# A change to a kernel

A Trainium2 kernel in raw Bass. Each change is traced through the code before it is run; then its result is given, and at the end why.

## The reference

~~~python
import numpy as np
import jax
import jax.numpy as jnp
def _softmax(x, axis=-1):
    return jax.nn.softmax(x, axis=axis)
def _gelu(x):
    return jax.nn.gelu(x, approximate=True)
def _silu(x):
    return jax.nn.silu(x)
def _sigmoid(x):
    return jax.nn.sigmoid(x)
def _layernorm(x, axis=-1, eps=1e-05):
    m = jnp.mean(x, axis=axis, keepdims=True)
    v = jnp.var(x, axis=axis, keepdims=True)
    return (x - m) / jnp.sqrt(v + eps)
def _scatter_add(tgt, idx, src, axis=0):
    return tgt.at[idx].add(src)
def _segment_sum(src, seg, n):
    return jax.ops.segment_sum(src, seg, n)
kernel_name = 'mk_macaron_d1_jaxref_r8_279c5a'
def setup_inputs(seed: int=0):
    np.random.seed(seed)
    _w = jnp.asarray
    def _L0_attn_setup():
        import jax, jax.numpy as jnp
        import numpy as np
        B, S, D = (1, 512, 128)
        H, KV, WIN = (8, 2, 32)
        HD = D // H
        FP16_MIN = -65504.0
        key = jax.random.key(seed)
        ks = jax.random.split(key, 10)
        sc = 0.02
        return {'x': jax.random.normal(ks[0], (B, S, D), dtype=jnp.float32), 'sink_bias': jnp.float32(0.0), 'Wq': jax.random.normal(ks[1], (H * HD, D), dtype=jnp.float32) * sc, 'bq': jnp.zeros((H * HD,), dtype=jnp.float32), 'Wk': jax.random.normal(ks[2], (KV * HD, D), dtype=jnp.float32) * sc, 'bk': jnp.zeros((KV * HD,), dtype=jnp.float32), 'Wv': jax.random.normal(ks[3], (KV * HD, D), dtype=jnp.float32) * sc, 'bv': jnp.zeros((KV * HD,), dtype=jnp.float32), 'Wo': jax.random.normal(ks[4], (D, H * HD), dtype=jnp.float32) * sc, 'bo': jnp.zeros((D,), dtype=jnp.float32)}
    _L0_attn_in = _L0_attn_setup()
    def _L0_ffn_setup():
        import jax, jax.numpy as jnp
        import numpy as np
        TOP_K = 2
        key = jax.random.key(seed)
        ks = jax.random.split(key, 6)
        B, S, H, F, E = (4, 256, 128, 512, 8)
        x = jax.random.normal(ks[0], (B, S, H), dtype=jnp.float32)
        gate_w = jax.random.normal(ks[1], (E, H), dtype=jnp.float32) * 0.02
        W1 = jax.random.normal(ks[2], (E, H, F), dtype=jnp.float32) * (1.0 / np.sqrt(H))
        b1 = jnp.zeros((E, F), dtype=jnp.float32)
        W2 = jax.random.normal(ks[3], (E, F, H), dtype=jnp.float32) * (1.0 / np.sqrt(F))
        b2 = jnp.zeros((E, H), dtype=jnp.float32)
        sW1 = jax.random.normal(ks[4], (H, F), dtype=jnp.float32) * (1.0 / np.sqrt(H))
        sb1 = jnp.zeros((F,), dtype=jnp.float32)
        sW2 = jax.random.normal(ks[5], (F, H), dtype=jnp.float32) * (1.0 / np.sqrt(F))
        sb2 = jnp.zeros((H,), dtype=jnp.float32)
        return {'x': x, 'gate_w': gate_w, 'W1': W1, 'b1': b1, 'W2': W2, 'b2': b2, 'sW1': sW1, 'sb1': sb1, 'sW2': sW2, 'sb2': sb2}
    _L0_ffn_in = _L0_ffn_setup()
    _d = {'L0_attn_x': _L0_attn_in['x'], 'L0_attn_sink_bias': _L0_attn_in['sink_bias'], 'L0_attn_Wq': _L0_attn_in['Wq'], 'L0_attn_bq': _L0_attn_in['bq'], 'L0_attn_Wk': _L0_attn_in['Wk'], 'L0_attn_bk': _L0_attn_in['bk'], 'L0_attn_Wv': _L0_attn_in['Wv'], 'L0_attn_bv': _L0_attn_in['bv'], 'L0_attn_Wo': _L0_attn_in['Wo'], 'L0_attn_bo': _L0_attn_in['bo'], 'L0_ffn_gate_w': _L0_ffn_in['gate_w'], 'L0_ffn_W1': _L0_ffn_in['W1'], 'L0_ffn_b1': _L0_ffn_in['b1'], 'L0_ffn_W2': _L0_ffn_in['W2'], 'L0_ffn_b2': _L0_ffn_in['b2'], 'L0_ffn_sW1': _L0_ffn_in['sW1'], 'L0_ffn_sb1': _L0_ffn_in['sb1'], 'L0_ffn_sW2': _L0_ffn_in['sW2'], 'L0_ffn_sb2': _L0_ffn_in['sb2']}
    _x0 = _d['L0_attn_x']
    _d['L0_attn_x'] = jax.random.normal(jax.random.fold_in(jax.random.key(seed), 1), (4, 512, 128), dtype=_x0.dtype)
    del _x0
    return _d
def reference(L0_attn_x, L0_attn_sink_bias, L0_attn_Wq, L0_attn_bq, L0_attn_Wk, L0_attn_bk, L0_attn_Wv, L0_attn_bv, L0_attn_Wo, L0_attn_bo, L0_ffn_gate_w, L0_ffn_W1, L0_ffn_b1, L0_ffn_W2, L0_ffn_b2, L0_ffn_sW1, L0_ffn_sb1, L0_ffn_sW2, L0_ffn_sb2):
    def _L0_attn_ref(x, sink_bias, Wq, bq, Wk, bk, Wv, bv, Wo, bo):
        import jax, jax.numpy as jnp
        import numpy as np
        B, S, D = (1, 512, 128)
        H, KV, WIN = (8, 2, 32)
        HD = D // H
        FP16_MIN = -65504.0
        b, s, d = x.shape
        q = (x @ Wq.T + bq).reshape(b, s, H, HD).transpose(0, 2, 1, 3)
        k = (x @ Wk.T + bk).reshape(b, s, KV, HD).transpose(0, 2, 1, 3)
        v = (x @ Wv.T + bv).reshape(b, s, KV, HD).transpose(0, 2, 1, 3)
        k = jnp.repeat(k, H // KV, axis=1)
        v = jnp.repeat(v, H // KV, axis=1)
        scores = jnp.einsum('bhqd,bhkd->bhqk', q, k) / jnp.sqrt(jnp.float32(HD))
        i = jnp.arange(s)[:, None]
        j = jnp.arange(s)[None, :]
        mask = (j <= i) & (j > i - WIN)
        scores = jnp.where(mask, scores, FP16_MIN)
        m = jnp.maximum(scores.max(axis=-1, keepdims=True), sink_bias)
        e = jnp.exp(scores - m)
        sink = jnp.exp(sink_bias - m)
        attn = e / (e.sum(axis=-1, keepdims=True) + sink)
        out = jnp.einsum('bhqk,bhkd->bhqd', attn, v)
        out = out.transpose(0, 2, 1, 3).reshape(b, s, H * HD)
        return out @ Wo.T + bo
    def _L0_ffn_ref(x, gate_w, W1, b1, W2, b2, sW1, sb1, sW2, sb2):
        import jax, jax.numpy as jnp
        import numpy as np
        TOP_K = 2
        B, S, H = x.shape
        E = gate_w.shape[0]
        x_flat = x.reshape(-1, H)
        logits = x_flat @ gate_w.T
        probs = jax.nn.softmax(logits.astype(jnp.float32), axis=-1)
        top_w, sel = jax.lax.top_k(probs, TOP_K)
        top_w = top_w / jnp.sum(top_w, axis=-1, keepdims=True)
        combine = jnp.sum(jax.nn.one_hot(sel, E, dtype=top_w.dtype) * top_w[..., None], axis=1)
        combine = combine.astype(x.dtype)
        h = jax.nn.gelu(jnp.einsum('th,ehf->tef', x_flat, W1) + b1[None], approximate=False)
        y = jnp.einsum('tef,efh->teh', h, W2) + b2[None]
        out = jnp.einsum('teh,te->th', y, combine)
        sh = jax.nn.gelu(x_flat @ sW1 + sb1, approximate=False)
        out = out + sh @ sW2 + sb2
        return out.reshape(B, S, H)
    x = L0_attn_x
    x = x + 0.5 * _L0_ffn_ref(_layernorm(x, axis=-1), L0_ffn_gate_w, L0_ffn_W1, L0_ffn_b1, L0_ffn_W2, L0_ffn_b2, L0_ffn_sW1, L0_ffn_sb1, L0_ffn_sW2, L0_ffn_sb2)
    x = x + _L0_attn_ref(_layernorm(x, axis=-1), L0_attn_sink_bias, L0_attn_Wq, L0_attn_bq, L0_attn_Wk, L0_attn_bk, L0_attn_Wv, L0_attn_bv, L0_attn_Wo, L0_attn_bo)
    x = x + 0.5 * _L0_ffn_ref(_layernorm(x, axis=-1), L0_ffn_gate_w, L0_ffn_W1, L0_ffn_b1, L0_ffn_W2, L0_ffn_b2, L0_ffn_sW1, L0_ffn_sb1, L0_ffn_sW2, L0_ffn_sb2)
    return x
_drawn_inputs = setup_inputs
def setup_inputs(seed=0):
    import zlib
    import numpy as np
    out = dict(_drawn_inputs(seed))
    spreads = {'L0_attn_bq': (0.0, 0.8),
     'L0_attn_bk': (0.0, 0.8),
     'L0_attn_bv': (0.0, 0.1),
     'L0_attn_bo': (0.0, 0.1),
     'L0_ffn_b1': (0.0, 0.1),
     'L0_ffn_b2': (0.0, 0.1),
     'L0_ffn_sb1': (0.0, 0.1),
     'L0_ffn_sb2': (0.0, 0.1)}
    factors = {'L0_attn_Wq': 8.0, 'L0_attn_Wk': 8.0, 'L0_attn_Wv': 2.994}
    for name, (base, spread) in spreads.items():
        noise = np.random.default_rng([zlib.crc32(name.encode()), seed]).standard_normal(out[name].shape)
        drawn = base * np.exp(spread * noise) if base else spread * noise
        out[name] = jnp.asarray(drawn.astype(out[name].dtype))
    for name, factor in factors.items():
        out[name] = (out[name] * factor).astype(out[name].dtype)
    return out
~~~

## The kernel

This version passes the check below. Parts that the changes do not touch are left out, as marked.

~~~python
from collections import namedtuple
from contextlib import ExitStack
import concourse.bass as bass
from concourse import mybir
ALU = mybir.AluOpType
ACT = mybir.ActivationFunctionType
AX = mybir.AxisListType
F32 = mybir.dt.float32
F16 = mybir.dt.float16
BF16 = mybir.dt.bfloat16
I32 = mybir.dt.int32
P = 128
WS = 64.0
# ... lines 14 to 16 left out
HT = 8
# ... lines 18 to 23 left out
UNITS = [u for part in ORDER for u in units_of(*part)]
# ... lines 25 to 28 left out
ROUTED = [u for u, unit in enumerate(UNITS) if unit.routed]
Y_USES = [(unit.ph, unit.routed, unit.i) for unit in UNITS if unit.routed or unit.c == 0]
Y_USE = [Y_USES.index((unit.ph, unit.routed, unit.i)) for unit in UNITS]
# ... lines 32 to 51 left out
    for h, base in enumerate((B0, B1)):
# ... lines 53 to 84 left out
MB = 4
# ... lines 86 to 99 left out
def macaron_kernel(nc, x_in, sink_in, wq_in, bq_in, wk_in, bk_in, wv_in, bv_in, wo_in, bo_in,
                   gate_in, w1_in, b1_in, w2_in, b2_in, sw1_in, sb1_in, sw2_in, sb2_in, out):
    NBLK, BT, D = x_in.shape
    E, _, F = w1_in.shape
    NE = E + 1
    SHARED = E
    TT = BT // P
    FC = F // P
# ... lines 108 to 114 left out
    WIN = 32
    STRIPS = BT // WIN
    HS = STRIPS // 2
# ... lines 118 to 120 left out
    assert D == P and NT == 2 * HT and RT == 2 * HTOK // P + E - 1 and TT == 4 and FC == 4
    with ExitStack() as ctx:
        def sb(name, shape, dt=F32):
            return ctx.enter_context(nc.sbuf_tensor(name, shape, dt))
        def sem(name):
            return ctx.enter_context(nc.semaphore(name))
        xr = [nc.dram_tensor(f"xr{ph}", (HTOK, 2 * D), F16).ap() for ph in range(4)]
# ... lines 128 to 130 left out
        m = ctx.enter_context(nc.psum_tensor("m", [P, MB, BT], F32))
        x = sb("x", [P, NT, D])
        stage = sb("stage", [P, NE * F])
        w1_raw = stage[:, :].rearrange("p (e f) -> p e f", f=F)
# ... lines 135 to 148 stand in the diff
        XR, XT, HB, YR = 8, 3, 4, 8
        xg = sb("xg", [P, XR, 2 * D], F16)
        xgt = sb("xgt", [P, XT, 2, 2, P], F16)
        h32 = sb("h32", [P, HB, BT])
# ... lines 153 to 159 stand in the diff
        gate_hi, gate_lo = sb("gate_hi", [P, E], F16), sb("gate_lo", [P, E], F16)
        lg = sb("lg", [P, HT, E])
        pair, before = sb("pair", [P, HT, E, E]), sb("before", [P, E, E])
        rank, chosen = sb("rank", [P, HT, E]), sb("chosen", [P, 2, HT, E])
        sel16 = sb("sel16", [P, HT, E], F16)
        tri, c128i, c128 = sb("tri", [P, E, E]), sb("c128i", [P, RT], I32), sb("c128", [P, RT])
        kk, tiles, based = sb("kk", [P, E, E]), sb("tiles", [P, E]), sb("based", [P, E, E])
        base, ends = sb("base", [P, E]), sb("ends", [P, E])
# ... lines 168 to 170 left out
        at_lane = sb("at_lane", [P, 2 * HT, P], F16)
        at_tile = sb("at_tile", [P, 2 * HT, RT])
        told = sb("told", [P, 2 * HT, 3, RT], F16)
# ... lines 174 to 183 left out
        aw_hi, aw_lo = sb("aw_hi", [P, AW], F16), sb("aw_lo", [P, AW], F16)
# ... lines 185 to 188 left out
        xa_hi, xa_lo = sb("xa_hi", [P, 2, WIN + BT], F16), sb("xa_lo", [P, 2, WIN + BT], F16)
        xres = sb("xres", [P, 2, TT, D])
        q32, k32 = sb("q32", [P, BT]), sb("k32", [P, BT])
        q_hi, q_lo = sb("q_hi", [P, BT], F16), sb("q_lo", [P, BT], F16)
        k_hi, k_lo = sb("k_hi", [P, 2, WIN + BT], F16), sb("k_lo", [P, 2, WIN + BT], F16)
# ... lines 194 to 203 left out
        stats, mv = sb("stats", [P, 2, TT, 6]), sb("mv", [P, 2, TT, 2])
        ve, rstd, nmr, xn = sb("ve", [P, 2, TT]), sb("rstd", [P, 2, TT]), sb("nmr", [P, 2, TT]), sb("xn", [P, 2, TT, D])
        x_loaded = [sem(f"x_loaded{b}") for b in range(NBLK)]
        w1_loaded = [sem(f"w1_loaded{e}") for e in range(NE)]
# ... lines 208 to 214 stand in the diff
        m_ready, m_done = sem("m_ready"), [sem(f"m_done{k}") for k in range(MB)]
        z_ready, gelu_done, unit_done = sem("z_ready"), sem("gelu_done"), sem("unit_done")
        y_used = [sem("y_used0"), sem("y_used1")]
        w1_copied = [sem(f"w1_copied{k}") for k in range(WR)]
        n_stats, n_aggr, n_var, n_rstd, n_nmr, n_xn = (
            sem(n) for n in ("n_stats", "n_aggr", "n_var", "n_rstd", "n_nmr", "n_xn"))
        pre_hi_done, pre_lo_done = sem("pre_hi_done"), sem("pre_lo_done")
        rows_stored = [sem(f"rows_stored{ph}") for ph in range(4)]
        router = [sem(f"router{ph}") for ph in range(4)]
        sel_ready, told_ready, rows_known, te_ready, th_ready = (
            sem(n) for n in ("sel_ready", "told_ready", "rows_known", "te_ready", "th_ready"))
        gap_ready, s_ready = sem("gap_ready"), sem("s_ready")
        gathered = [sem(f"gathered{k}") for k in range(XR)]
        returned = [sem(f"returned{k}") for k in range(YR)]
        yc_loaded = [sem("yc_loaded0"), sem("yc_loaded1")]
        comb_step, combined = sem("comb_step"), sem("combined")
        xa_hi_done, q_hi_done, q_split, q_ready = sem("xa_hi_done"), sem("q_hi_done"), sem("q_split"), sem("q_ready")
        v_ready, mx_done, mxs_done = sem("v_ready"), sem("mx_done"), sem("mxs_done")
        p_ready, exp_done = sem("p_ready"), sem("exp_done")
        den_done, rden_done, ot_ready = sem("den_done"), sem("rden_done"), sem("ot_ready")
        xres_done, stored = sem("xres_done"), sem("stored")
        def bank(k):
# ... lines 237 to 242 stand in the diff
            if k >= MB:
                moved(pe, k - MB)
        def result_out(eng, u):
            eng.wait_ge(y_used[Y_USE[u] % 2], Y_USE[u] // 2 + 1)
        def landed(eng, r):
            eng.wait_ge(returned[r % YR], 16 * (r // YR + 1))
        def tiles_of(b):
            return slice(TT * b, TT * (b + 1))
        def norm_no(kind, b):
            return NORMS.index((kind, b))
        NORMS = [("pre", 0), ("pre", 1)] + [("pre" if s[0] == "stats" else "att", s[1]) for s in in_order(
            {s: at for s, at in DVE_AT.items() if s[0] in ("stats", "att_stats")})]
        def strided(ap, offset, dims):
            return bass.AP(ap.tensor, offset, dims)
# ... lines 257 to 259 left out
        def _(sp):
            def load_x(b):
                sp.dma_start(x[:, tiles_of(b)], x_in[b].rearrange("(t p) d -> p t d", p=P)).then_inc(x_loaded[b], 16)
            def load_w(e):
                sp.dma_start(w1_raw[:, e], sw1_in if e == SHARED else w1_in[e]).then_inc(w1_loaded[e], 16)
                src = sw2_in if e == SHARED else w2_in[e]
                sp.dma_start(w2[:, e], src.rearrange("(c p) h -> p c h", p=P)).then_inc(w2_loaded[e], 16)
            def load_attention():
                sp.dma_start(wq_raw[:, :], wq_in).then_inc(aw_loaded, 16)
                for g in range(G):
                    r = g * HG * HD
                    sp.dma_start(wk_raw[r:r + HG * HD, :], strided(wk_in, g * HD * D, [[0, HG], [D, HD], [1, D]]))\
                        .then_inc(aw_loaded, 16)
                    sp.dma_start(bk[r:r + HG * HD, :], strided(bk_in, g * HD, [[0, HG], [1, HD], [1, 1]]))\
                        .then_inc(aw_loaded, 16)
                sp.dma_start(wv_raw[:, :], wv_in).then_inc(aw_loaded, 16)
                sp.dma_start(wo_raw[:, :], wo_in).then_inc(aw_loaded, 16)
                sp.dma_start(bq[:, :], bq_in.rearrange("(p a) -> p a", a=1)).then_inc(aw_loaded, 16)
                sp.dma_start(bv[:, :], strided(bv_in, 0, [[0, P], [1, KVD]])).then_inc(aw_loaded, 16)
                sp.dma_start(bo[:, :], strided(bo_in, 0, [[0, P], [1, D]])).then_inc(aw_loaded, 16)
                sp.dma_start(sink[:, :], strided(sink_in, 0, [[0, P], [1, 1]])).then_inc(aw_loaded, 16)
            def store_rows(ph):
                for j in range(2):
                    sp.wait_ge(pre_lo_done, 2 * ph + j + 1)
                    rows = slice(j * TT * P, (j + 1) * TT * P)
                    sp.dma_start(xr[ph][rows].rearrange("(t p) r -> p t r", p=P), xs[ph % 2][:, TT * j:TT * (j + 1)])\
                        .then_inc(rows_stored[ph], 16)
            def copy_weights(r):
                ph, _, i, _ = UNITS[ROUTED[r]]
                if i == 0:
# ... lines 290 to 301 stand in the diff
                    landed(sp, r)
                if ph > 0:
                    sp.wait_ge(combined, 2 * ph)
                for j in range(2):
                    rows = slice(j * TT * P * 2, (j + 1) * TT * P * 2)
                    sp.dma_start(yc[:, TT * j:TT * (j + 1)],
                                 yd[ph][rows].rearrange("(t p k) d -> p t k d", p=P, k=2)).then_inc(yc_loaded[j], 16)
            def store(b):
                sp.wait_ge(combined, 4 + b + 1)
                sp.dma_start(out[b].rearrange("(t p) d -> p t d", p=P), x[:, tiles_of(b)]).then_inc(stored, 16)
            def extras(n):
                for stage in in_order(SP_AT):
# ... lines 314 to 316 left out
                    if name == "rows":
# ... lines 318 to 326 left out
            load_w(SHARED)
# ... lines 328 to 331 left out
            for n in range(-1, NU + LAG):
                extras(n)
                for r, u in enumerate(ROUTED):
# ... lines 335 to 339 left out
            sp.wait_ge(stored, 16 * NBLK)
        @block.gpsimd
        def _(pool):
# ... lines 343 to 346 left out
            def gather(r):
                ph, _, i, _ = UNITS[ROUTED[r]]
# ... lines 349 to 351 left out
                if r >= XR:
                    old = UNITS[ROUTED[r - XR]]
                    pool.wait_ge(m_ready, USE[("xtr", old.ph, old.i // 2)] + 1)
                pool.indirect_dma_start(
                    out=xg[:, r % XR, :], out_offset=None, in_=xr[ph],
                    in_offset=bass.IndirectOffsetOnAxis(ap=from_row[:, ph, i:i + 1], axis=0)).then_inc(gathered[r % XR], 16)
            def give_back(r):
                ph, _, i, _ = UNITS[ROUTED[r]]
                result_out(pool, ROUTED[r])
                pool.indirect_dma_start(
                    out=yd[ph], out_offset=bass.IndirectOffsetOnAxis(ap=to_row[:, ph, i:i + 1], axis=0),
# ... lines 363 to 367 left out
            def extras(n):
                for stage in in_order(POOL_AT):
                    if int(POOL_AT[stage] // 1) != n:
                        continue
                    name, arg = stage[0], stage[1:]
                    if name == "pow":
                        inv_std("pre", *arg)
                    if name == "att_pow":
# ... lines 376 to 382 stand in the diff
            pool.affine_select(out=ident[:, :], in_=ident[:, :], compare_op=ALU.not_equal, fill=1.0,
                               base=0, pattern=[[-1, P]], channel_multiplier=1).then_inc(made, 1)
            pool.memset(upper16[:, :], 1.0)
            pool.memset(before[:, :, :], 0.0)
            pool.memset(tri[:, :, :], 128.0).then_inc(made, 1)
            pool.iota(coli[:, :], [[1, P]], base=0, channel_multiplier=0)
            pool.iota(c128i[:, :], [[P, RT]], base=0, channel_multiplier=0)
            pool.iota(padi[:, :], [[-P, RT]], base=-2 * HTOK, channel_multiplier=-1)
            pool.iota(rowi[:, 0:1], [[0, 1]], base=0, channel_multiplier=1)
            pool.iota(id_i[:, 0, :].rearrange("p (k t) -> p k t", t=HT), [[1, 2], [2 * P, HT]], base=0,
                      channel_multiplier=2)
            pool.iota(id_i[:, 1, :].rearrange("p (k t) -> p k t", t=HT), [[0, 2], [P, HT]], base=0,
                      channel_multiplier=1).then_inc(rows_made, 1)
            inv_std("pre", 0)
            inv_std("pre", 1)
            pool.wait_ge(made, 3)
            pool.affine_select(out=before[:, :, :], in_=before[:, :, :], compare_op=ALU.is_gt, fill=1.2e-38,
                               base=0, pattern=[[1, E], [-1, E]], channel_multiplier=0).then_inc(made, 1)
            pool.affine_select(out=upper16[:, :], in_=upper16[:, :], compare_op=ALU.is_gt, fill=0.0,
                               base=0, pattern=[[1, P]], channel_multiplier=-1)
            pool.affine_select(out=tri[:, :, :], in_=tri[:, :, :], compare_op=ALU.is_gt, fill=0.0,
                               base=0, pattern=[[1, E], [-1, E]], channel_multiplier=0)
# ... lines 405 to 417 stand in the diff
                    if u + LAG + 1 == n:
                        give_back(r)
                for r, u in enumerate(ROUTED):
                    if max(u - ROWS_AHEAD, KNOWN[UNITS[u].ph]) == n:
                        gather(r)
        @block.tensor
        def _(pe):
            experts = {}
            def first_routed(u):
                ph, _, i, _ = UNITS[u]
# ... lines 428 to 448 stand in the diff
                    pe.wait_ge(w_split, 1)
                if c == 0:
                    moved(pe, USE[("tr", ph, 2 * g)])
                    moved(pe, USE[("tr", ph, 2 * g + 1)])
                tokens = slice(g * BT, (g + 1) * BT)
                three(z[:, u % 2, :], sw1[:, c, :], sw1[:, FC + c, :], xt[ph % 2][:, 0, tokens], xt[ph % 2][:, 1, tokens])\
                    .then_inc(z_ready, 1)
            def first_product(u):
                if u >= 2:
                    pe.wait_ge(gelu_done, u - 1)
# ... lines 459 to 466 left out
            def second_routed(u):
                open_result(u)
                e = experts[u]
                to = y[:, Y_USE[u] % 2, 0:D]
                pe.wait_ge(gelu_done, u + 1)
                for c in range(FC):
                    pe.matmul(to, h32[:, u % HB, c * P:(c + 1) * P],
                              w2[:, bass.ds(e, 1), c, :].rearrange("p a d -> p (a d)"), start=(c == 0), stop=False,
                              skip_group_check=True)
                pe.matmul(to, ones16[:, :], wb2[:, bass.ds(e, 1), :].rearrange("p a d -> p (a d)"), start=False, stop=True,
                          skip_group_check=True).then_inc(unit_done, 1)
            def second_shared(u):
                ph, _, g, c = UNITS[u]
                to = y[:, Y_USE[u] % 2, :]
                if u == 0:
                    pe.wait_ge(w2_loaded[SHARED], 16)
                if c == 0:
                    open_result(u)
                pe.wait_ge(gelu_done, u + 1)
                for t in range(TT):
                    op = pe.matmul(to[:, t * D:(t + 1) * D], h32[:, u % HB, t * P:(t + 1) * P], w2[:, SHARED, c, :],
                                   start=(c == 0 and t == 0), stop=False, skip_group_check=True)
                if c == FC - 1:
                    if u == FC - 1:
                        pe.wait_ge(b_ready, 1)
                    op = pe.matmul(to.rearrange("p (t d) -> p t d", d=D), ones16[:, :],
                                   wb2[:, SHARED, :].unsqueeze(1).broadcast_to([P, TT, D]), start=False, stop=True,
                                   skip_group_check=True)
# ... lines 495 to 507 left out
            def turn_tokens(ph, q):
# ... lines 509 to 511 left out
                if ph >= 2 and q == 0:
                    pe.wait_ge(z_ready, S0[ph - 2] + 8)
# ... lines 514 to 516 left out
                op.then_inc(m_ready, 1)
            def turn_rows(ph, q):
# ... lines 519 to 527 left out
                op.then_inc(m_ready, 1)
            def logits(ph):
# ... lines 530 to 535 left out
                for t in range(HT):
                    cols = slice(t * P, (t + 1) * P)
                    op = three(bank(k)[:, t * E:(t + 1) * E], xt[ph % 2][:, 0, cols], xt[ph % 2][:, 1, cols],
                               gate_hi[:, :], gate_lo[:, :], start=(t == 0))
                op.then_inc(m_ready, 1)
            def positions(ph):
# ... lines 542 to 550 left out
                op.then_inc(m_ready, 1)
            def tell_slots(ph):
# ... lines 553 to 558 left out
                op.then_inc(m_ready, 1)
            def turn_weights():
# ... lines 561 to 567 left out
                pe.transpose(bank(k)[:, AW:AW + P], wo_perm[:, :], ident[:, :]).then_inc(m_ready, 1)
            def turn_attended(b):
# ... lines 570 to 575 left out
                op.then_inc(m_ready, 1)
            def queries_keys(b):
# ... lines 578 to 584 left out
                three(bank(k), aw_hi[:, 0:P], aw_lo[:, 0:P], xh, xl).then_inc(m_ready, 1)
                three(bank(k + 1), aw_hi[:, P:2 * P], aw_lo[:, P:2 * P], xh, xl).then_inc(m_ready, 1)
            def values(b):
# ... lines 588 to 595 left out
                op.then_inc(m_ready, 1)
            def scores(b, hf):
# ... lines 598 to 613 left out
                op.then_inc(m_ready, 2)
            def turn_probs(b, hf):
                pe.wait_ge(exp_done, b + 1)
                for g in range(G):
# ... lines 618 to 622 left out
                    op.then_inc(m_ready, 1)
            def outputs(b, hf):
# ... lines 625 to 627 left out
                for g in range(G):
                    moved(pe, USE[("pt", b, hf)] + g)
                    for j in range(HS // 2):
                        at = (j * G + g) * 2 * VC
                        jj = hf * (HS // 2) + j
                        op = pe.matmul(bank(k)[:, at:at + 2 * VC], pt[:, hf, g, j, :],
                                       v32[:, b % 2, jj, g, :, :].rearrange("p a c -> p (a c)"),
                                       start=(j == 0 and g == 0), stop=True, skip_group_check=True)
                op.then_inc(m_ready, 1)
            def project(b):
# ... lines 638 to 640 left out
                for t in range(TT):
                    cols = slice(t * P, (t + 1) * P)
                    op = pe.matmul(bank(k)[:, cols], ot[:, b % 2, cols], wo[:, :], start=(t == 0), stop=True,
                                   skip_group_check=True)
                op.then_inc(m_ready, 1)
            def extras(n):
                for stage in in_order(PE_AT):
# ... lines 648 to 671 left out
                        turn_probs(*arg)
                    if name == "pv":
                        outputs(*arg)
                    if name == "proj":
# ... lines 676 to 684 stand in the diff
            for n in range(NU + LAG):
                if n < NU:
                    first_product(n)
                if n >= LAG:
                    second_product(n - LAG)
                extras(n)
        @block.scalar
        def _(act):
            def gelu(u):
                act.wait_ge(z_ready, u + 1)
# ... lines 695 to 701 stand in the diff
                        .then_inc(gelu_done, 1)
            def rows_out(u):
                r = ROUTED.index(u)
                if r >= YR:
                    landed(act, r - YR)
                act.wait_ge(unit_done, u + 1)
# ... lines 708 to 714 stand in the diff
                n = norm_no(kind, b)
                s, T = n % 2, TT * (b % NBLK)
                act.wait_ge(n_rstd, n + 1)
                act.wait_ge(n_nmr, n + 1)
                if n >= 2:
                    old, ob = NORMS[n - 2]
                    if old == "att":
                        act.wait_ge(m_ready, USE[("att_tr", ob)] + 1)
                    else:
                        act.wait_ge(pre_lo_done, ob + 1)
                for t in range(TT):
                    op = act.activation(xn[:, s, t, :], x[:, T + t, :], ACT.Identity, bias=nmr[:, s, t:t + 1],
                                        scale=rstd[:, s, t:t + 1])
                op.then_inc(n_xn, 1)
            def pre_hi(g):
# ... lines 730 to 734 left out
                act.activation(xs[ph % 2][:, TT * j:TT * (j + 1), 0:D], xn[:, n % 2], ACT.Copy).then_inc(pre_hi_done, 1)
            def evict_rows(ph, q):
                k = USE[("xtr", ph, q)]
                n = min(2, RT - 2 * q)
                act.wait_ge(m_ready, k + 1)
                if q >= XT:
                    act.wait_ge(z_ready, R0[ph] + 2 * (q - XT) + 2)
                elif ph > 0:
                    act.wait_ge(z_ready, R0[ph - 1] + RT)
                act.activation(xgt[:, q % XT, 0:n].rearrange("p t k d -> p (t k d)"), bank16(k)[:, 0:2 * n * P], ACT.Copy)\
                    .then_inc(m_done[k % MB], 1)
            def attended_hi(b):
                k = USE[("att_tr", b)]
                act.wait_ge(m_ready, k + 1)
                act.activation(xa_hi[:, b % 2, WIN:], bank(k), ACT.Copy).then_inc(xa_hi_done, 1)
            def queries_keys32(b):
# ... lines 751 to 753 left out
                act.wait_ge(m_ready, k + 1)
                act.activation(q32[:, :], bank(k), ACT.Identity, bias=bq4[:, :], scale=0.25 / WS)\
                    .then_inc(m_done[k % MB], 1)
                act.wait_ge(m_ready, k + 2)
                act.activation(k32[:, :], bank(k + 1), ACT.Identity, bias=bk[:, :], scale=1 / WS)\
# ... lines 759 to 761 left out
                if b >= 2:
                    act.wait_ge(m_ready, USE[("scores", b - 2, 1)] + 2)
                act.activation(q_hi[:, :], q32[:, :], ACT.Copy).then_inc(q_hi_done, 1)
                act.activation(k_hi[:, b % 2, WIN:], k32[:, :], ACT.Copy).then_inc(q_hi_done, 1)
# ... lines 766 to 769 left out
            def probs_turned(b, hf):
                k = USE[("pt", b, hf)]
                for g in range(G):
                    act.wait_ge(m_ready, k + g + 1)
                    if b >= 1:
                        act.wait_ge(m_ready, USE[("pv", b - 1, hf)] + 1)
                    act.activation(pt[:, hf, g].rearrange("p j k -> p (j k)"), bank(k + g), ACT.Copy)\
                        .then_inc(m_done[(k + g) % MB], 1)
            def tanh(ph):
# ... lines 779 to 781 left out
                act.activation(th[:, :], gap[:, :], ACT.Tanh, scale=0.5).then_inc(th_ready, 1)
            def turned_weights_hi():
                k = USE[("turn_w",)]
                act.wait_ge(m_ready, k + 1)
                act.activation(aw_hi[:, :], bank(k)[:, 0:AW], ACT.Copy, scale=WS).then_inc(aw_hi_done, 1)
                act.activation(wo[:, :], bank(k)[:, AW:AW + P], ACT.Copy).then_inc(aw_hi_done, 1)
                act.activation(bq4[:, :], bq[:, :], ACT.Copy, scale=0.25).then_inc(aw_hi_done, 1)
            def extras(n):
                for stage in in_order(ACT_AT):
# ... lines 791 to 807 left out
                        probs_turned(*arg)
                    if name == "tanh":
                        tanh(*arg)
                    if name == "w_hi":
# ... lines 812 to 835 stand in the diff
                if n >= LAG and UNITS[n - LAG].routed:
                    rows_out(n - LAG)
                for e, at in SPLIT_HI_AT.items():
                    if at == n:
# ... lines 840 to 842 left out
        def _(dve):
# ... lines 844 to 869 left out
            def shift(kind, b):
                n = norm_no(kind, b)
                dve.wait_ge(n_rstd, n + 1)
                dve.scalar_tensor_tensor(nmr[:, n % 2], mv[:, n % 2, :, 0], -1.0, rstd[:, n % 2], ALU.mult, ALU.mult)\
                    .then_inc(n_nmr, 1)
            def pre_lo(g):
                n = norm_no("pre", g)
                ph, j = g // 2, g % 2
                rows = xs[ph % 2][:, TT * j:TT * (j + 1)]
                dve.wait_ge(pre_hi_done, g + 1)
                dve.tensor_tensor(rows[:, :, D:2 * D], xn[:, n % 2], rows[:, :, 0:D], ALU.subtract)\
                    .then_inc(pre_lo_done, 1)
            def evict_tokens(ph, q):
                k = USE[("tr", ph, q)]
                dve.wait_ge(m_ready, k + 1)
                for part in range(2):
                    to = xt[ph % 2][:, part, 2 * q * P:(2 * q + 2) * P].rearrange("p (t d) -> p t d", d=P)
                    op = dve.tensor_copy(to, bank16(k).rearrange("p (t k d) -> p t k d", k=2, d=P)[:, :, part, :])
                op.then_inc(m_done[k % MB], 1)
            def add_shared(u):
# ... lines 890 to 894 left out
                dve.scalar_tensor_tensor(x[:, tiles_of(b), :], y[:, use % 2, :].rearrange("p (t d) -> p t d", d=D), 0.5,
                                         x[:, tiles_of(b), :], ALU.mult, ALU.add).then_inc(y_used[use % 2], 1)
                x_last[b] = (y_used[use % 2], use // 2 + 1)
            def pick_experts(ph):
                k = USE[("logits", ph)]
                dve.wait_ge(m_ready, k + 1)
                if ph == 0:
                    dve.wait_ge(made, 5)
                dve.tensor_scalar(lg[:, :, :], bank(k)[:, 0:HT * E].rearrange("p (t e) -> p t e", e=E), 1 / WS, None,
                                  ALU.mult).then_inc(m_done[k % MB], 1)
# ... lines 905 to 910 left out
                if ph > 0:
                    dve.wait_ge(m_ready, USE[("pos", ph - 1)] + 1)
# ... lines 913 to 921 left out
                dve.tensor_tensor(gap[:, :], lpair[:, 0], lpair[:, 1], ALU.subtract).then_inc(gap_ready, 1)
            def place_pairs(ph):
                k = USE[("pos", ph)]
                dve.wait_ge(m_ready, k + 1)
# ... lines 926 to 942 left out
                chained(dve.tensor_tensor(start[:, :], slot32[:, :], lane[:, :], ALU.subtract), ph)
                if ph > 0:
                    dve.wait_ge(m_ready, USE[("idx", ph - 1)] + 1)
# ... lines 946 to 949 left out
                for a in range(2):
                    dve.tensor_tensor(told[:, :, a, :], at_tile[:, :, :],
                                      id32[:, a, :].unsqueeze(2).broadcast_to([P, 2 * HT, RT]), ALU.mult)
                dve.tensor_copy(told[:, :, 2, :], at_tile[:, :, :]).then_inc(told_ready, 1)
                chained(dve.scalar_tensor_tensor(ends[:, :], tiles[:, :], 128.0, base[:, :], ALU.mult, ALU.add), ph)
# ... lines 955 to 958 left out
            def know_rows(ph):
                k = USE[("idx", ph)]
                dve.wait_ge(m_ready, k + 1)
                chained(dve.scalar_tensor_tensor(padded[:, :], bank(k)[:, 2 * RT:3 * RT], -1.0, pad[:, :], ALU.add, ALU.mult),
                        ph)
                dve.tensor_copy(from_row[:, ph], bank(k)[:, RT:2 * RT])
                dve.tensor_tensor(to_row[:, ph], bank(k)[:, 0:RT], padded[:, :], ALU.add).then_inc(m_done[k % MB], 1)
                moved(dve, k)
                dve.sem_inc(rows_known, 1)
            def gates(ph):
                dve.wait_ge(th_ready, ph + 1)
                dve.tensor_scalar(s_gate[:, ph, 0], th[:, :], 1.0, 0.25, ALU.add, ALU.mult)
                dve.tensor_scalar(s_gate[:, ph, 1], th[:, :], -0.25, 0.25, ALU.mult, ALU.add).then_inc(s_ready, 1)
            def combine(ph, j):
# ... lines 973 to 977 left out
                for k in range(2):
                    for t in range(TT * j, TT * (j + 1)):
                        to = x[:, HT * (ph % 2) + t, :]
                        op = dve.scalar_tensor_tensor(to, yc[:, t, k, :], s_gate[:, ph, k, t:t + 1], to, ALU.mult,
                                                      ALU.add)
                    if k == 0:
                        op.then_inc(comb_step, 1)
                        dve.wait_ge(comb_step, n + 1)
                op.then_inc(combined, 1)
# ... lines 987 to 1000 stand in the diff
                k = USE[("att_tr", b)]
                dve.wait_ge(xa_hi_done, b + 1)
                dve.tensor_tensor(xa_lo[:, b % 2, WIN:], bank(k), xa_hi[:, b % 2, WIN:], ALU.subtract)\
                    .then_inc(m_done[k % MB], 1)
            def split_masked(b):
                s = b % 2
                dve.wait_ge(q_hi_done, 2 * b + 2)
                dve.tensor_tensor(q_lo[:, :], q32[:, :], q_hi[:, :], ALU.subtract)
                dve.tensor_tensor(k_lo[:, s, WIN:], k32[:, :], k_hi[:, s, WIN:], ALU.subtract).then_inc(q_split, 1)
                dve.wait_ge(q_split, b + 1)
                if b > 0:
                    dve.wait_ge(m_ready, USE[("scores", b - 1, 1)] + 2)
                for part, src in ((0, q_hi), (1, q_lo)):
                    for h in range(HG):
                        op = dve.tensor_scalar(qm[:, part, :, h, :], src[:, :].rearrange("p (s q) -> p s q", q=WIN),
                                               head[:, h:h + 1], None, ALU.mult)
                op.then_inc(q_ready, 1)
            def keep_values(b):
                k = USE[("v", b)]
                s = b % 2
                dve.wait_ge(m_ready, k + 1)
                src = bank(k)[:, 0:HS * KVD].rearrange("p (j g d) -> p j g d", g=G, d=HD)
                for par in range(2):
                    r = slice(par * KW, (par + 1) * KW)
                    op = dve.scalar_tensor_tensor(
                        v32[r, s, :, :, par, 0:HD], src[r], 1 / WS,
                        bv[r, :].rearrange("p (g d) -> p g d", d=HD).unsqueeze(1).broadcast_to([KW, HS, G, HD]), ALU.mult,
# ... lines 1028 to 1031 left out
            def softmax_less_max(b, hf):
                k = USE[("scores", b, hf)]
                n = 2 * b + hf
                to = probs[:, b % 2, hf]
                dve.wait_ge(m_ready, k + 2)
                for g in range(G):
                    op = dve.tensor_reduce(mx[:, g * HS:(g + 1) * HS],
                                           bank(k + g).rearrange("p (s k) -> p s k", k=KW), AX.X, ALU.max)
# ... lines 1040 to 1043 left out
                if b >= 2:
                    dve.wait_ge(m_ready, USE[("pt", b - 2, hf)] + 2)
# ... lines 1046 to 1052 left out
            def outputs_norm(b, hf):
# ... lines 1054 to 1056 left out
                dve.wait_ge(m_ready, k + 1)
# ... lines 1058 to 1068 left out
                if b >= 2 and hf == 0:
                    dve.wait_ge(m_ready, USE[("proj", b - 2)] + 1)
                cols = slice(hf * HS * WIN, (hf + 1) * HS * WIN)
                dve.transpose(ot[:, b % 2, cols], o32[:, :, :, :].rearrange("p s g d -> p (s g d)")).then_inc(ot_ready, 1)
            def add_attended(b):
                k = USE[("proj", b)]
                dve.wait_ge(xres_done, b + 1)
                dve.wait_ge(m_ready, k + 1)
# ... lines 1077 to 1088 left out
            def window_masks():
# ... lines 1090 to 1097 left out
                dve.tensor_scalar(near[:, :], near[:, :], 0.0, MASKED, ALU.is_le, ALU.mult).then_inc(masks_made, 1)
# ... lines 1099 to 1114 left out
            def extras(n):
                for stage in in_order(DVE_AT):
# ... lines 1117 to 1122 left out
                    if name == "lo":
# ... lines 1124 to 1140 left out
                    if name == "w_lo":
                        k = USE[("turn_w",)]
                        dve.wait_ge(aw_hi_done, 2)
                        dve.scalar_tensor_tensor(aw_lo[:, :], bank(k)[:, 0:AW], WS, aw_hi[:, :], ALU.mult, ALU.subtract)\
# ... lines 1145 to 1158 left out
                    if name == "smax":
                        softmax_less_max(*arg)
                    if name == "pv_norm":
                        outputs_norm(*arg)
# ... lines 1163 to 1169 stand in the diff
            dve.tensor_copy(ident16[:, :], ident[:, :])
            dve.tensor_copy(identb[:, :], ident[:, :]).then_inc(dve_made, 1)
            for g in range(2):
                statistics("pre", g)
# ... lines 1174 to 1177 left out
            dve.scalar_tensor_tensor(gate_lo[:, :], bank(0)[:, 0:E], WS, gate_hi[:, :], ALU.mult, ALU.subtract)\
# ... lines 1179 to 1185 left out
            split_lo(SHARED, 0)
            pick_experts(0)
            split_biases_lo()
            for n in range(NU + LAG):
                if n >= LAG and not UNITS[n - LAG].routed and UNITS[n - LAG].c == FC - 1:
# ... lines 1191 to 1218 left out
~~~

## The check

Each version is built for the chip and then run in the instruction-level simulator with its race detector on. The run must end, and the outputs must be finite and agree with the reference within bounds. A version can fail by a data race, a semaphore race, a deadlock, NaN or inf, wrong values, a read of memory that it has not written, or a refusal by the build. The simulator fills memory that was never written with NaN and refuses most reads of bytes that still belong to an earlier tile.

## Change 1, to the kernel above

~~~diff
--- before.py
+++ after.py
@@ -135,14 +135,15 @@
         yc = stage[:, 0:HT * 2 * D].rearrange("p (t k d) -> p t k d", k=2, d=D)
         qm = stage[:, HT * 2 * D:HT * 2 * D + BT * HG].bitcast(F16)\
             .rearrange("p (k s h q) -> p k s h q", k=2, h=HG, q=WIN)
-        WC = 2 * FC + 1
-        w1 = sb("w1", [P, E, WC, P], F16)
+        WW = 2 * FC * P
+        w1 = sb("w1", [P, E, WW + 2 * FC], F16)
         WR = 4
-        w1_tile = sb("w1_tile", [P, WR, WC, P], F16)
+        w1_tile = sb("w1_tile", [P, WR, WW + 2 * FC], F16)
         sw1 = sb("sw1", [P, 2 * FC, P], F16)
         w2 = sb("w2", [P, NE, FC, D])
         wb2 = sb("wb2", [P, NE, D], F16)
-        b_raw = sb("b_raw", [64, NE, 2, P])
+        b_raw = sb("b_raw", [64, NE, P])
+        b1_raw = sb("b1_raw", [E * FC, P])
         sb1_raw, sb1 = sb("sb1_raw", [FC, P]), sb("sb1", [P, FC])
         xs = [sb(f"xs{h}", [P, HT, 2 * D], F16) for h in range(2)]
         xt = [sb(f"xt{h}", [P, 2, HT * P], F16) for h in range(2)]
@@ -153,7 +154,6 @@
         ysb = sb("ysb", [P, YR, D])
         ident, ident16, identb = sb("ident", [P, P]), sb("ident16", [P, P], F16), sb("identb", [P, P], BF16)
         upper16, ones16 = sb("upper16", [P, P], F16), sb("ones16", [P, P], F16)
-        pick16 = sb("pick16", [P, FC, P], F16)
         coli, col, col16 = sb("coli", [P, P], I32), sb("col", [P, P]), sb("col16", [P, P], F16)
         rowi, row_q, row_h = sb("rowi", [P, 3], I32), sb("row_q", [P, 1]), sb("row_h", [P, 1])
         gate_raw = sb("gate_raw", [E, D])
@@ -208,7 +208,7 @@
         w2_loaded = [sem(f"w2_loaded{e}") for e in range(NE)]
         gate_loaded, b_loaded, aw_loaded = sem("gate_loaded"), sem("b_loaded"), sem("aw_loaded")
         made, dve_made, b_zeroed, rows_made = sem("made"), sem("dve_made"), sem("b_zeroed"), sem("rows_made")
-        b_hi_done, b_ready = sem("b_hi_done"), sem("b_ready")
+        b_hi_done, b_ready, b1_ready = sem("b_hi_done"), sem("b_ready"), sem("b1_ready")
         gate_hi_done, gate_ready = sem("gate_hi_done"), sem("gate_ready")
         w_hi_done, w_split = sem("w_hi_done"), sem("w_split")
         wo_ready, aw_hi_done, aw_ready, masks_made = sem("wo_ready"), sem("aw_hi_done"), sem("aw_ready"), sem("masks_made")
@@ -237,6 +237,8 @@
             return m[:, k % MB, :]
         def bank16(k):
             return m[:, k % MB, 0:BT // 2].bitcast(F16)
+        def w1_part(e, part):
+            return w1[:, e, part * FC * P:(part + 1) * FC * P].rearrange("p (c f) -> p c f", f=P)
         def moved(eng, k):
             eng.wait_ge(m_done[k % MB], k // MB + 1)
         def bank_free(pe, k):
@@ -290,12 +292,13 @@
                     sp.wait_ge(te_ready, ph + 1)
                 if r == 0:
                     sp.wait_ge(w_split, NE)
-                    sp.wait_ge(b_ready, 1)
+                    sp.wait_ge(b1_ready, 1)
                 if r >= WR:
                     sp.wait_ge(z_ready, ROUTED[r - WR] + 1)
+                    sp.wait_ge(gelu_done, ROUTED[r - WR] + 1)
                 e = sp.value_load(te[0:1, ph, i:i + 1], min_val=0, max_val=E - 1)
-                sp.dma_start(w1_tile[:, r % WR].rearrange("p c f -> p (c f)"),
-                             w1[:, bass.ds(e, 1)].rearrange("p a c f -> p (a c f)")).then_inc(w1_copied[r % WR], 16)
+                sp.dma_start(w1_tile[:, r % WR], w1[:, bass.ds(e, 1)].rearrange("p a c -> p (a c)"))\
+                    .then_inc(w1_copied[r % WR], 16)
             def load_y(ph):
                 first = routed_no(ph, 0)
                 for r in range(first + RT - YR, first + RT):
@@ -376,7 +379,7 @@
                         inv_std("att", *arg)
                     if name == "xres":
                         residual(*arg)
-            pool.memset(b_raw[:, :, :, :], 0.0).then_inc(b_zeroed, 1)
+            pool.memset(b_raw[:, :, :], 0.0).then_inc(b_zeroed, 1)
             pool.memset(half[:, :], -0.5)
             pool.memset(ident[:, :], 0.0).then_inc(made, 1)
             pool.wait_ge(made, 1)
@@ -405,13 +408,6 @@
             pool.wait_ge(made, 4)
             pool.affine_select(out=before[:, :, :], in_=before[:, :, :], compare_op=ALU.not_equal, fill=3e38,
                                base=0, pattern=[[1, E], [-1, E]], channel_multiplier=0).then_inc(made, 1)
-            pool.memset(pick16[:, :, :], 0.0).then_inc(made, 1)
-            pool.wait_ge(made, 6)
-            pool.affine_select(out=pick16[:, :, :], in_=pick16[:, :, :], compare_op=ALU.not_equal, fill=1.0,
-                               base=0, pattern=[[-1, FC], [0, P]], channel_multiplier=1).then_inc(made, 1)
-            pool.wait_ge(made, 7)
-            pool.affine_select(out=pick16[:, :, :], in_=pick16[:, :, :], compare_op=ALU.not_equal, fill=1.0,
-                               base=-32, pattern=[[-1, FC], [0, P]], channel_multiplier=1).then_inc(made, 1)
             for n in range(NU + LAG + 2):
                 extras(n)
                 for r, u in enumerate(ROUTED):
@@ -428,21 +424,18 @@
                 r = routed_no(ph, i)
                 if i == 0:
                     pe.wait_ge(te_ready, ph + 1)
-                if r == 0:
-                    pe.wait_ge(made, 8)
                 experts[u] = pe.value_load(te[0:1, ph, i:i + 1], min_val=0, max_val=E - 1)
                 moved(pe, USE[("xtr", ph, i // 2)])
                 pe.wait_ge(w1_copied[r % WR], 16 * (r // WR + 1))
-                w = w1_tile[:, r % WR]
+                w = w1_tile[:, r % WR, 0:WW].rearrange("p (c f) -> p c f", f=P)
                 hi, lo = xgt[:, (i // 2) % XT, i % 2, 0, :], xgt[:, (i // 2) % XT, i % 2, 1, :]
                 to = z[:, u % 2, :]
                 for c in range(FC):
                     part = to[:, c * P:(c + 1) * P]
                     pe.matmul(part, w[:, c, :], hi, start=(c == 0), stop=False, skip_group_check=True)
                     pe.matmul(part, w[:, c, :], lo, start=False, stop=False, skip_group_check=True)
-                    pe.matmul(part, w[:, FC + c, :], hi, start=False, stop=False, skip_group_check=True)
-                pe.matmul(to, w[:, 2 * FC, :], pick16[:, :, :].rearrange("p c f -> p (c f)"), start=False, stop=True,
-                          skip_group_check=True).then_inc(z_ready, 1)
+                    op = pe.matmul(part, w[:, FC + c, :], hi, start=False, stop=True, skip_group_check=True)
+                op.then_inc(z_ready, 1)
             def first_shared(u):
                 ph, _, g, c = UNITS[u]
                 if u == 0:
@@ -676,9 +669,10 @@
                         project(*arg)
             pe.wait_ge(made, 2)
             pe.wait_ge(dve_made, 3)
-            pe.wait_ge(gate_loaded, 2 * 16)
+            pe.wait_ge(gate_loaded, 3 * 16)
             pe.transpose(bank(0)[:, 0:E], gate_raw[:, :], ident[0:E, 0:E])
-            pe.transpose(bank(0)[:, E:E + FC], sb1_raw[:, :], ident[0:FC, 0:FC]).then_inc(m_ready, 1)
+            pe.transpose(bank(0)[:, E:E + FC], sb1_raw[:, :], ident[0:FC, 0:FC])
+            pe.transpose(bank(0)[:, E + FC:E + FC + E * FC], b1_raw[:, :], ident[0:E * FC, 0:E * FC]).then_inc(m_ready, 1)
             for q in range(4):
                 turn_tokens(0, q)
             logits(0)
@@ -695,7 +689,14 @@
                 if u >= HB:
                     act.wait_ge(unit_done, u - HB + 1)
                 if UNITS[u].routed:
-                    act.activation(h32[:, u % HB, :], z[:, u % 2, :], ACT.Gelu, scale=1 / WS).then_inc(gelu_done, 1)
+                    r = ROUTED.index(u)
+                    act.wait_ge(w1_copied[r % WR], 16 * (r // WR + 1))
+                    bias = w1_tile[:, r % WR, WW:].bitcast(F32)
+                    for c in range(FC):
+                        cols = slice(c * P, (c + 1) * P)
+                        op = act.activation(h32[:, u % HB, cols], z[:, u % 2, cols], ACT.Gelu, bias=bias[:, c:c + 1],
+                                            scale=1 / WS)
+                    op.then_inc(gelu_done, 1)
                 else:
                     c = UNITS[u].c
                     act.activation(h32[:, u % HB, :], z[:, u % 2, :], ACT.Gelu, bias=sb1[:, c:c + 1], scale=1 / WS)\
@@ -708,7 +709,7 @@
                 act.activation(ysb[:, r % YR, :], y[:, Y_USE[u] % 2, 0:D], ACT.Copy).then_inc(y_used[Y_USE[u] % 2], 1)
             def split_hi(e, n):
                 act.wait_ge(w1_loaded[e], 16)
-                to = sw1[:, 0:FC, :] if e == SHARED else w1[:, e, 0:FC, :]
+                to = sw1[:, 0:FC, :] if e == SHARED else w1_part(e, 0)
                 act.activation(to, w1_raw[:, e].rearrange("p (c f) -> p c f", f=P), ACT.Copy, scale=WS)\
                     .then_inc(w_hi_done, 1)
             def normalized(kind, b):
@@ -812,24 +813,25 @@
                         turned_weights_hi()
             act.dma_start(gate_raw[:, :], gate_in).then_inc(gate_loaded, 16)
             act.dma_start(sb1_raw[:, :], sb1_in.rearrange("(c p) -> c p", p=P)).then_inc(gate_loaded, 16)
+            act.dma_start(b1_raw[:, :], b1_in.rearrange("e (c p) -> (e c) p", p=P)).then_inc(gate_loaded, 16)
             act.wait_ge(b_zeroed, 1)
             for r in (0, 32):
-                act.dma_start(b_raw[r:r + 1, 0:E, 1, :], b2_in.rearrange("(a e) p -> a e p", a=1)).then_inc(b_loaded, 16)
-                act.dma_start(b_raw[r:r + 1, SHARED, 1, :], sb2_in.rearrange("(a p) -> a p", a=1)).then_inc(b_loaded, 16)
-                act.dma_start(b_raw[r:r + FC, 0:E, 0, :], b1_in.rearrange("e (c p) -> c e p", c=FC)).then_inc(b_loaded, 16)
+                act.dma_start(b_raw[r:r + 1, 0:E, :], b2_in.rearrange("(a e) p -> a e p", a=1)).then_inc(b_loaded, 16)
+                act.dma_start(b_raw[r:r + 1, SHARED, :], sb2_in.rearrange("(a p) -> a p", a=1)).then_inc(b_loaded, 16)
             act.wait_ge(dve_made, 1)
             act.activation(warm[:, :], zero[:, :], ACT.Gelu)
             act.wait_ge(m_ready, 1)
             act.activation(sb1[:, :], bank(0)[:, E:E + FC], ACT.Copy)
+            act.activation(w1[:, :, WW:].bitcast(F32), bank(0)[:, E + FC:E + FC + E * FC].rearrange("p (e c) -> p e c", c=FC),
+                           ACT.Copy).then_inc(b1_ready, 1)
             act.activation(gate_hi[:, :], bank(0)[:, 0:E], ACT.Copy, scale=WS).then_inc(gate_hi_done, 1)
             for g in range(2):
                 normalized("pre", g)
                 pre_hi(g)
             split_hi(SHARED, 0)
-            act.wait_ge(b_loaded, 6 * 16)
+            act.wait_ge(b_loaded, 4 * 16)
             act.wait_ge(dve_made, 2)
-            act.activation(wb2[0:64, :, :], b_raw[:, :, 1, :], ACT.Copy).then_inc(b_hi_done, 1)
-            act.activation(w1[0:64, :, 2 * FC, :], b_raw[:, 0:E, 0, :], ACT.Copy, scale=WS).then_inc(b_hi_done, 1)
+            act.activation(wb2[0:64, :, :], b_raw[:, :, :], ACT.Copy).then_inc(b_hi_done, 1)
             for n in range(NU + LAG):
                 if n < NU:
                     gelu(n)
@@ -987,14 +989,10 @@
                 x_last[b] = (combined, n + 1)
             def split_biases_lo():
                 dve.wait_ge(b_hi_done, 1)
-                dve.tensor_tensor(wb2[32:64, :, :], b_raw[32:64, :, 1, :], wb2[32:64, :, :], ALU.subtract)
-                rows = w1[32:64, :, 2 * FC, :]
-                dve.wait_ge(b_hi_done, 2)
-                dve.scalar_tensor_tensor(rows, b_raw[32:64, 0:E, 0, :], WS, rows, ALU.mult, ALU.subtract)\
-                    .then_inc(b_ready, 1)
+                dve.tensor_tensor(wb2[32:64, :, :], b_raw[32:64, :, :], wb2[32:64, :, :], ALU.subtract).then_inc(b_ready, 1)
             def split_lo(e, n):
                 dve.wait_ge(w_hi_done, n + 1)
-                hi, lo = (sw1[:, 0:FC, :], sw1[:, FC:, :]) if e == SHARED else (w1[:, e, 0:FC, :], w1[:, e, FC:2 * FC, :])
+                hi, lo = (sw1[:, 0:FC, :], sw1[:, FC:, :]) if e == SHARED else (w1_part(e, 0), w1_part(e, 1))
                 dve.scalar_tensor_tensor(lo, w1_raw[:, e].rearrange("p (c f) -> p c f", f=P), WS, hi, ALU.mult,
                                          ALU.subtract).then_inc(w_split, 1)
             def attended_lo(b):
@@ -1163,7 +1161,6 @@
                     if name == "xadd":
                         add_attended(*arg)
             dve.memset(zero[:, :], 0.0).then_inc(dve_made, 1)
-            dve.memset(w1[:, :, 2 * FC, :], 0.0)
             dve.memset(wb2[:, :, :], 0.0).then_inc(dve_made, 1)
             dve.memset(ones16[:, :], 1.0)
             dve.wait_ge(made, 2)
~~~

### Trace

1. Hunks in order.
 - `w1` and `w1_tile` become flat F16 rows of `WW + 2*FC` per expert or slot. `b_raw` loses its b1 half, and `b1_raw` [32, P] is new.
 - `pick16` goes. `b1_ready` and `w1_part` are added.
 - `copy_weights`: SP waits on `b1_ready` instead of `b_ready`, adds a `gelu_done` wait, and issues a flat DMA.
 - Pool: smaller memset, and three `made` increments go.
 - `first_routed`: the bias matmul and the wait for `made` 8 go.
 - PE start: `gate_loaded` goes to 48, with a third transpose into bank 0.
 - `gelu`: four activations with a bias from `w1_tile`. `split_hi` takes `w1_part`.
 - ACT start: b1 DMA, `b_loaded` 64, bias eviction into `w1`, one `b_hi_done`.
 - DVE: bias split reduced, `split_lo` views, and the `w1` memset goes.

2. Layout. FC=4 and P=128 give WW = 1024, so a row is 1032 F16 = 2064 bytes. Old `w1` was 8·9·128·2 = 18432 bytes; new is 8·2064 = 16512. `w1_tile` shrinks from 9216 to 8256 and `b_raw` from 9216 to 4608; `b1_raw` adds 512. Space falls.

3. Is the F32 view aligned? For expert e the bias starts at e·2064+2048 bytes, for slot s at s·2064+2048; both are multiples of 4. Eight F16 become four F32, and the expert step of 1032 F16 is 516 F32, whole. The ScalarE operands are element aligned.

4. Who writes every byte of `w1` now that the memset is gone? Columns 0..511 come from `split_hi`, 512..1023 from `split_lo` (`w1_part(e, 1)`), and 1024..1031 from the new activation. SP waits `w_split` >= 9 and `b1_ready` >= 1 before copy 0. Each `w_split` follows a `w_hi_done`, so the copy reads only written bytes.

5. Bias values. `b1_in.rearrange("e (c p) -> (e c) p")` puts b1[e, 128c+p] at row 4e+c. The transpose of [32,128] with `ident[0:32, 0:32]` gives bank 0 columns 12..43, with column 12+4e+c on partition p. The eviction views these as (e c) and writes `w1[:, e, WW:]`. In `gelu`, `bias[:, c:c+1]` is b1[e, 128c+p], matching z columns of chunk c, whose partitions are the chunk's features. ACTIVATE computes func(scale·in + bias), and z holds 64 times the product, so an unscaled bias is right. Former code multiplied b1 by WS because it entered before the scale.

6. Does the third transpose disturb bank 0? It may clear written bits, but the two earlier transposes are finished values and their data stay. PE writes land in order and `m_ready` is on the last. `gate_loaded` has three DMAs, 48 in total, and all are awaited.

7. Could ACT's longer read of bank 0 meet DVE's `gate_lo` read? The bias eviction stands before `gate_hi`, which increments `gate_hi_done`; ScalarE is strict FIFO. DVE's wait before `gate_lo` is left out and not in the diff. It needs `gate_hi`'s data, and that increment now also follows the bias read.

8. Routed product accumulation. The first matmul at c=0 has `start=True`, clearing the bank's bits in all quadrants. At c=1, 2, 3 the first hi product finds its columns clear and overwrites; lo and the low-weight product add. Does `stop=True` at each c end anything early? The Trainium skill's page on PSUM (Partial Sum Buffer) says `last_mm` has no observable effect, and `skip_group_check=True` remains. `z_ready` is on the twelfth matmul, and MATMULs complete in order.

9. Slot reuse in `w1_tile`. Copies r=0..3 fill slots 0..3 without reuse waits. For r=4, SP waits z of routed unit 0 and `gelu_done` >= ROUTED[0]+1. That increment is on the last of four FIFO activations, so all bias reads are over. A middle r=9 waits on unit 5, slot 1; the last r waits on r−4 likewise. ACT waits `w1_copied[r % WR]` for 16·(r//4+1). Could copy r+4 add to that semaphore before the wait passes? No, since that copy needs this gelu finished.

10. Can the added SP wait form a cycle? gelu of ROUTED[r−4] needs copy r−4, earlier on SP, and `unit_done` four units back. The exact SP positions are left out; on the printed lines the dependency points backward. ACT's added wait names a copy PE already needed for that z.

11. z and h32 hazards. `first_product` waits `gelu_done` u−1 before reusing z; `second_routed` waits u+1 before reading h32. One increment per unit remains, so the counts hold.

12. Shared and b2 biases. Two rows times two DMAs give 64, as awaited. Memset `b_zeroed` precedes the DMAs. ACT waits `dve_made` 2 for the `wb2` memset. DVE's subtraction has both inputs at partition 32, then `b_ready`; PE waits `b_ready` at u=3 before its first `wb2` matmul.

13. Removed `made` 6..8: printed waits are 1 to 5, and `made` still reaches 5. `pick16` has no remaining printed reader. The PE wait for 8 guarded that operand; `te` and `xgt` have their own waits.

14. Could the flat copy alter the F32 bias? Source and destination are both F16, so it is a byte copy with no cast. Low halves of fp32 words may look like F16 NaN patterns; the only arithmetic reader uses the F32 view. Whether the simulator objects to such patterns inside a DMA is not decided by the printed lines, and is the residual risk.

15. Weighing: data, counts and ordering agree. The riskiest new access is ACT's bias read of `w1_tile`, closed by `act.wait_ge(w1_copied[r % WR], ...)` before it and `sp.wait_ge(gelu_done, ROUTED[r - WR] + 1)` before the overwrite. The forecast is a pass, with a NaN report on the F16-typed bias bytes as the chief alternative.

Verdict before the run: it passes the check (chance of passing: 77 in 100).

### Result

The version produced NaN or inf.

~~~text
NonfiniteError: w1 has 21 nan elements, 0.015897529069767442%
~~~

## Trying a fix

Step 14 found this. The message's 21 elements at 0.015897529769067442% imply 132096 = 128·1032, exactly one expert's row read by the flat copy of `w1`. The repair makes the copy's view F32: bias words stay finite, and a pair of finite F16 weights cannot form an F32 NaN or infinity.

~~~diff
--- before.py
+++ after.py
@@ -137,5 +137,5 @@
             .rearrange("p (k s h q) -> p k s h q", k=2, h=HG, q=WIN)
         WW = 2 * FC * P
-        w1 = sb("w1", [P, E, WW + 2 * FC], F16)
+        w1 = sb("w1", [P, E, WW // 2 + FC])
         WR = 4
         w1_tile = sb("w1_tile", [P, WR, WW + 2 * FC], F16)
@@ -239,5 +239,6 @@
             return m[:, k % MB, 0:BT // 2].bitcast(F16)
         def w1_part(e, part):
-            return w1[:, e, part * FC * P:(part + 1) * FC * P].rearrange("p (c f) -> p c f", f=P)
+            half_row = WW // 4
+            return w1[:, e, part * half_row:(part + 1) * half_row].bitcast(F16).rearrange("p (c f) -> p c f", f=P)
         def moved(eng, k):
             eng.wait_ge(m_done[k % MB], k // MB + 1)
@@ -298,5 +299,5 @@
                     sp.wait_ge(gelu_done, ROUTED[r - WR] + 1)
                 e = sp.value_load(te[0:1, ph, i:i + 1], min_val=0, max_val=E - 1)
-                sp.dma_start(w1_tile[:, r % WR], w1[:, bass.ds(e, 1)].rearrange("p a c -> p (a c)"))\
+                sp.dma_start(w1_tile[:, r % WR].bitcast(F32), w1[:, bass.ds(e, 1)].rearrange("p a c -> p (a c)"))\
                     .then_inc(w1_copied[r % WR], 16)
             def load_y(ph):
@@ -823,5 +824,5 @@
             act.wait_ge(m_ready, 1)
             act.activation(sb1[:, :], bank(0)[:, E:E + FC], ACT.Copy)
-            act.activation(w1[:, :, WW:].bitcast(F32), bank(0)[:, E + FC:E + FC + E * FC].rearrange("p (e c) -> p e c", c=FC),
+            act.activation(w1[:, :, WW // 2:], bank(0)[:, E + FC:E + FC + E * FC].rearrange("p (e c) -> p e c", c=FC),
                            ACT.Copy).then_inc(b1_ready, 1)
             act.activation(gate_hi[:, :], bank(0)[:, 0:E], ACT.Copy, scale=WS).then_inc(gate_hi_done, 1)
~~~

Each row stays 2064 bytes: 516 F32 words, 512 of packed weights and 4 of bias. Both copy sides are F32, so bytes pass uncast, and every F16 reader sees only weights. Space and counts are unchanged. The remaining risks are a left-out F16 use of `w1`, the bitcast of a sliced row, and a hazard in the routed units that the early stop hid. A pass is likely. Chance of passing: 88 in 100.

The patched version passed the check.

The run confirms that reading the copied row as F32 lets the check pass; the patched version was not run on a chip, and no hunk was tested alone. The patch only quiets the check: the copy moves the same 2064 bytes per partition as before, in the same order. It gives up no overlap and no part of the change. `w1_tile` is still declared F16, so a later whole-row F16 reader would meet the same report.

## Why change 1 failed

The two runs fit this rule: the checker judges a DMA's source in the dtype of its access pattern, although a copy does no arithmetic. The repair changed the declared type of `w1` and the type of the copy's source view together, so the copy alone does not tell which of the two the checker goes by.

Before the change the b1 rows in `w1` were F16 values, a high part and a remainder, so every element was a finite F16. The fp32 words put there by `w1[:, :, WW:].bitcast(F32)` have low halves of arbitrary mantissa bits.

A chip would not be harmed: the Trainium skill's page on DMA makes a transfer a cast only when the dtypes differ or the destination is float32r, and in the failing version both sides were F16.

The trace in hindsight. Step 14 named the exact bytes, "Low halves of fp32 words may look like F16 NaN patterns", and left the checker's answer open with "is not decided by the printed lines". Step 15 went wrong: it gave the pass the larger weight. That "the only arithmetic reader uses the F32 view" is true, but the check lists NaN or inf among the failures and does not limit this to arithmetic readers.

The printed code allowed a count. `b1` is drawn with spread 0.1, so its low mantissa bits are effectively random, and about 1 in 32 low halves has the five ones of an F16 NaN exponent. With 128 · 4 biases per expert about 16 are expected, so a NaN pattern is practically certain in every copied row. Step 15 made it only "the chief alternative" and called ACT's bias read the riskiest new access, when that was the `sp.dma_start` from `w1`.

Step 3 tested the F32 view for alignment, not what the F16 name would show over the same bytes. Steps 2, 5 and 9, on the layout, the bias values and the slot waits, hold, and the patched version keeps what they describe.

To carry over. When fp32 data are packed into a tensor declared in a 16-bit float type, check every reader, plain DMA copies included, in the dtype of its own access pattern, and count how many words could look like NaN. Declaring the container F32 and viewing finite F16 pairs inside it does not create that pattern.
